# Graph message-passing layer with summed edge messages, residual update and normalisation

A Trainium2 kernel in Tile, and a series of changes to it. Each change is traced through the code, then its result is given.

The kernel walks 200000 edges, sorted by destination, in 261 steps of six 128-edge tiles; each step gathers source rows, forms hidden messages in `edge_part` and `node_part` under PSUM tag `pc`, and `collect` adds them into a 480-column node window `ps` (tag `sums`) and a count row `pn` (tag `cnt`). `UPD` cuts the steps into `K` periods; `close` copies a period's window to SBUF, and `carry` adds the 32 columns at the next period's start offset into that period's window. Each period then passes through `update`, `activated`, `residual`, `evacuate`, `statistics`, `deviation`, `norm` and `store`, spread over later steps by `due` and `earlier`, except that the last period skips `evacuate`. Tracked reads and writes of each tile order the engines, and a slot is given on after the last access to its tile. `checks` raises a flag when the edge list does not fit the fixed periods or windows, and a general path then recomputes every row.

## The inputs

The reference program's inputs, by name, type and shape:

~~~text
x: float32 [12500, 64]
src: int32 [200000]
dst: int32 [200000]
edge_attr_32: float32 [200000, 32]
L0_gnn_mW1: float32 [160, 128]
L0_gnn_mb1: float32 [128]
L0_gnn_mW2: float32 [128, 64]
L0_gnn_mb2: float32 [64]
L0_gnn_uW1: float32 [128, 128]
L0_gnn_ub1: float32 [128]
L0_gnn_uW2: float32 [128, 64]
L0_gnn_ub2: float32 [64]
~~~

## The kernel

This version passes the check below.

~~~python
from contextlib import ExitStack
import numpy as np
import concourse.bass as bass
import concourse.tile as tile
from concourse import mybir
from concourse.masks import make_identity
from concourse._compat import with_exitstack
F32 = mybir.dt.float32
I32 = mybir.dt.int32
AF = mybir.ActivationFunctionType
ALU = mybir.AluOpType
AX = mybir.AxisListType
ET = mybir.EngineType
P = 128
N, D, DE, DH = 12500, 64, 32, 128
E = 200000
EPS = 1e-5
NB = -(-N // P)
NPAD = NB * P
NT = -(-E // P)
SUB = 6
SUP = 12
NSUP = -(-NT // SUP)
NTP = NSUP * SUP
EPAD = NTP * P
NSUB = -(-NT // SUB)
WIN = 32
TPP = -(-NTP // P)
EBULK = TPP * P * P
PADDST = -100000
PADWIN = 1000000
EK, SK = (0, P - DE), (DE, DE + WIN)
ROWB = 9
XG = 10
NCH = 8
HB = NCH // 2
EARLY = NCH * P
GE = 26
BS = 11
UB = 4
NCOL = (-(-N // P) + UB) * P
UN = 448
UW = UN + WIN
ONE = D - 1
LS = 8
def shared(g):
    return next((n for n in (12, 6, 4, 3, 2) if n * 2 * N * P * (g + 1) <= (WIN - 8) * E * NSUP), 1)
def opener(t):
    return t - t % SUP % shared(t // SUP)
def listed(s):
    return sorted({opener(t) for t in range(s * SUB, (s + 1) * SUB)})
LISTS = [t for s in range(NSUP * SUP // SUB) for t in (listed(s) + [listed(s)[-1]] * LS)[:LS]]
XCOLS = NB * P
XBASE = 8320
U8 = mybir.dt.uint8
YBASE = XBASE + 4 * XCOLS
FIRST, GAPS = 16, (3, 2)
COPIED = []
while FIRST + sum(GAPS) * (len(COPIED) // len(GAPS)) + sum(GAPS[:len(COPIED) % len(GAPS)]) < NSUB - 6:
    COPIED.append(FIRST + sum(GAPS) * (len(COPIED) // len(GAPS)) + sum(GAPS[:len(COPIED) % len(GAPS)]))
RNDS = -(-len(COPIED) // len(GAPS))
LAST = 4 * (N - 1)
ACTS, CHUNK = 64, 8
def updates():
    def node(s):
        return N * min(1.0, s * SUB * P / E) ** 2
    at = [0]
    for s in range(1, NSUB):
        if s > at[-1] and node(s + 1) - node(at[-1]) > UN - WIN:
            at.append(s)
    return at
UPD = updates()
UL = min(UB, -(-int(N * (1 - (UPD[-1] * SUB * P / E) ** 2) + WIN) // P)) * P
@with_exitstack
def gnn_kernel(ctx: ExitStack, tc: tile.TileContext, x1T, x, eT, e_rows, src, src_row, dst, dst_row, wlist, wrow, wnext, whalf,
               mW1, mb1, mW2, mb2, uW1, ub1, uW2, ub2, out):
    nc = tc.nc
    const = ctx.enter_context(tc.tile_pool(name="const", bufs=1))
    dram = ctx.enter_context(tc.tile_pool(name="dram", bufs=1, space=bass.MemoryType.DRAM))
    psum = ctx.enter_context(tc.tile_pool(name="psum", bufs=2, space=bass.MemoryType.PSUM))
    A = dram.tile([NPAD, DH], F32, name="tab_a")
    B = dram.tile([NPAD, DH], F32, name="tab_b")
    B0 = dram.tile([EARLY, DH], F32, name="tab_b0")
    BF = mybir.dt.bfloat16
    K = len(UPD)
    xtop = const.tile([P, XCOLS], F32, name="xtop")
    xbot = const.tile([P, XCOLS], F32, name="xbot")
    src_s = const.tile([P, NT], I32, name="src_s")
    wint = const.tile([1, len(LISTS)], I32, name="wint")
    past = const.tile([1, 1], F32, name="past")
    cols = const.tile([RNDS * len(GAPS), 2 * P], I32, name="cols")
    col_a = const.tile([RNDS * len(GAPS), P, 2], I32, name="col_a")
    w1b = const.tile([P, DH], F32, name="w1b")
    b1 = const.tile([P, DH], F32, name="b1")
    sums_s = [const.tile([P, UW], F32, name=f"sums_s{k}") for k in range(2)]
    xw = [const.tile([P, UB * P], F32, name=f"xw{k}") for k in range(2)]
    hT = const.tile([DH, UB * P], F32, name="hTu")
    rhs = [const.tile([P, SUP // 2, DH], F32, name=f"rhs{k}") for k in range(2)]
    operand = [const.tile([P, SUP // 2, P], F32, name=f"l{k}") for k in range(3)]
    w1a = const.tile([P, DH], F32, name="w1a")
    w2 = const.tile([DH, D], F32, name="w2")
    b2c = const.tile([D, 1], F32, name="b2c")
    u1a = const.tile([D, DH], F32, name="u1a")
    uz = const.tile([P, DH], F32, name="uz")
    ub1_s = const.tile([DH, 1], F32, name="ub1_s")
    u2 = const.tile([DH, D], F32, name="u2")
    ux = const.tile([P, D], F32, name="ux")
    w2u = const.tile([DH, DH], F32, name="w2u")
    ident = const.tile([P, P], F32, name="ident")
    eps = const.tile([P, 1], F32, name="eps")
    ones = const.tile([P, 1], F32, name="ones")
    slot_i = const.tile([P, WIN], I32, name="slot_i")
    pidx_i = const.tile([P, 1], I32, name="pidx_i")
    pidx = const.tile([P, 1], F32, name="pidx")
    one = const.tile([P, 1], BF, name="one")
    zero_b = const.tile([P, UW], BF, name="zero_b")
    cpool = ctx.enter_context(tc.tile_pool(name="cpsum", bufs=1, space=bass.MemoryType.PSUM))
    cps = cpool.tile([P, WIN + SUP], F32, name="cps")
    slot = cps[:, :WIN]
    drc = const.tile([P, NT], F32, name="drc")
    flag_i = const.tile([1, 1], I32, name="flag_i")
    usup = const.tile([1, K], I32, name="usup")
    ustep = const.tile([1, K], I32, name="ustep")
    woff = const.tile([1, len(LISTS)], I32, name="woff")
    wh = const.tile([P, NTP // 2], I32, name="wh")
    wa = const.tile([SUP, NSUP], I32, name="wa")
    wb = const.tile([SUP, NSUP], I32, name="wb")
    rows = ctx.enter_context(tc.tile_pool(name="rows", bufs=ROWB))
    xg = {}
    def frees(s):
        a = (XG + 1) // 2 + s - XG - ROWB
        return min(2 * a + 1, XG - 1) if a < (XG + 1) // 2 else XG + a - (XG + 1) // 2
    def tiles(s):
        return range(s * SUB, min((s + 1) * SUB, NT))
    def gathered_tiles(s):
        return tiles(s)[:SUB - 2 * (s in COPIED)]
    def gather(s):
        if s >= XG or s % 2 == 0:
            buf = rows.tile([P, SUB, DH], F32, name="xg")
        else:
            buf = xg[s - 1][0]
        if s < XG:
            a = buf.rearrange("p k (b d) -> p (k b) d", d=D)[:, s % 2 * SUB:(s % 2 + 1) * SUB, :]
        else:
            a = buf.rearrange("p (b k) d -> p k b d", b=2)
        for i, t in enumerate(gathered_tiles(s)):
            nc.gpsimd.indirect_dma_start(
                out=a[:, i, :] if s < XG else a[:, i // 2, i % 2, :], out_offset=None, in_=A[:, :] if s >= XG else x[:, :],
                in_offset=bass.IndirectOffsetOnAxis(ap=src_s[:, t:t + 1], axis=0))
        xg[s] = buf, a
    with tc.tile_pool(name="sup", bufs=2) as sup, tc.tile_pool(name="work", bufs=2) as work, tc.manual_schedule():
        L, S, SB, xs, hs, pcs, sums = {}, {}, {}, {}, {}, {}, {}
        pt = psum.tile([P, SUB // 2, P], F32, name="pt", tag="sums")
        def loadd(g):
            l = operand[g % 3]
            o = g * SUP * P
            dv = dst_row[:, o:o + SUP * P].rearrange("o (k b e) -> o b k e", b=2, e=P)
            for b in range(2):
                q = SK[b]
                nc.sync.dma_start(l[q:q + WIN].bitcast(I32), dv[:, b].broadcast_to([WIN, SUP // 2, P]))
            L[g] = l
        def select(g, at=None):
            nt = min(SUP, NT - g * SUP)
            l = L[g]
            c = WIN + SUP // 2 * (g % 2)
            node = cps[:, c:c + SUP // 2]
            nc.vector.tensor_scalar(node, wh[:, g * SUP // 2:(g + 1) * SUP // 2], pidx, None, op0=ALU.add)
            for r in ([slice(0, P)] if g > 2 else [slice(q, q + WIN) for q in SK]):
                nc.vector.tensor_tensor(l[r], l[r].bitcast(I32),
                                        node[r].unsqueeze(2).broadcast_to([r.stop - r.start, SUP // 2, P]),
                                        op=ALU.is_equal)
            if at is not None:
                joined(at, 1, 3)
            s = sup.tile([P, SUP, WIN], F32, name="sel")
            nc.vector.tensor_tensor(s[:, :nt], slot.unsqueeze(1).broadcast_to([P, nt, WIN]),
                                    drc[:, g * SUP:g * SUP + nt].unsqueeze(2).broadcast_to([P, nt, WIN]),
                                    op=ALU.is_equal)
            S[g] = s
        def counts(g):
            SB[g] = S[g].bitcast(BF).rearrange("p k (w h) -> p k w h", h=2)
        def load(g):
            for b in range(2):
                q = EK[b]
                nc.sync.dma_start(L[g][q:q + DE], eT[g, b])
        def windows(s):
            g = s // (SUP // SUB)
            n = shared(g)
            r = rhs[g % 2]
            tab, last = (B0, EARLY - WIN) if g < GE else (B, N - 1)
            at = [t for t in listed(s) if t < NT]
            skip = sum(t < s * SUB for t in at)
            if skip == len(at):
                return
            _, ws = nc.values_load_multi_w_load_instructions(
                wint[0:1, s * LS:s * LS + len(at)], engines=[ET.SP], min_val=0, max_val=last,
                skip_runtime_bounds_check_because="destinations are node numbers")
            for t, w in list(zip(at, ws))[skip:]:
                k, b = divmod(t % SUP, 2) if n == 1 else (t % SUP // n, 0)
                if n == 1:
                    nc.sync.dma_start(r[SK[b]:SK[b] + WIN, k, :], tab[bass.ds(w, WIN), :])
                else:
                    nc.sync.dma_start(r[SK[0]:SK[1] + WIN, k, :],
                                      tab[bass.ds(w, WIN), :].unsqueeze(0).broadcast_to([2, WIN, DH]))
        def transpose(s):
            a = xg.pop(s)[1]
            xt = work.tile([P, SUB // 2, P], F32, name="xt", bufs=1)
            for k in range(SUB // 2):
                nc.tensor.transpose(pt[:, k, :], a[:, 2 * k:2 * k + 2].rearrange("p k d -> p (k d)"), ident)
            nc.scalar.copy(xt, pt)
            xs[s] = xt
        def columns_list():
            for r in range(len(GAPS)):
                v = src_row[:, ((FIRST + sum(GAPS[:r])) * SUB + SUB - 2) * P:]
                nc.sync.dma_start(cols[r * RNDS:(r + 1) * RNDS],
                                  bass.AP(v.tensor, v.offset, [[sum(GAPS) * SUB * P, RNDS], [1, 2 * P]]))
            cv = cols.rearrange("k (b e) -> k b e", b=2)
            for b, base in enumerate((XBASE, YBASE)):
                nc.vector.tensor_scalar(col_a[:, :, b], cv[:, b], 4.0, float(base), op0=ALU.mult, op1=ALU.add)
        x8, y8 = xtop.bitcast(U8), xbot.bitcast(U8)
        def portion(s, total, unit):
            rate, found = sum(GAPS) / len(GAPS), []
            begin = min(c - 2 - (j + 1) * rate for j, c in enumerate(COPIED[:len(GAPS)]))
            for j, c in enumerate(COPIED):
                lo, hi = (min(-(-int(total * (s + d - begin - j * rate) / rate * 16 + 0.5) // (16 * unit)) * unit, total) for d in (0, 1))
                lo = max(lo, 0)
                if lo < hi:
                    if c not in xc:
                        xc[c] = work.tile([P, P], F32, name="xc")
                    found.append((xc[c], j % len(GAPS) * RNDS + j // len(GAPS), lo, hi))
            return found
        def addresses(k, a, m, engine):
            _, v = nc.values_load_multi_w_load_instructions(
                col_a.rearrange("k e b -> k (e b)")[k:k + 1, 2 * a:2 * m], engines=[engine], min_val=XBASE,
                max_val=YBASE + LAST, skip_runtime_bounds_check_because="sources are node numbers")
            v = [w.with_bounds(min_val=base, max_val=base + LAST, guaranteed_mod_val=0, out_of_modulus=4)
                 for w, base in zip(v, (XBASE, YBASE) * (m - a))]
            return [(e, x8[:, bass.ds(v[2 * (e - a)] - XBASE, 4)], y8[:, bass.ds(v[2 * (e - a) + 1] - YBASE, 4)])
                    for e in range(a, m)]
        def share(todo, part, of):
            n = -(-len(todo) // of)
            todo = todo[part * n:part * n + n]
            while todo:
                o, k, a = todo[0]
                m = min(len([t for t in todo if t[1] == k]), CHUNK // 2)
                todo = todo[m:]
                yield o, k, a, a + 2 * m
        def singly(s, part, of):
            todo = [(o, k, e) for o, k, lo, hi in portion(s, ACTS, 2) for e in range(lo, hi, 2)]
            for o, k, a, m in share(todo, part, of):
                for e, top, bot in addresses(k, a, m, ET.Activation):
                    nc.scalar.activation(o[:, e:e + 1], top.bitcast(F32), AF.Identity, bias=bot.bitcast(F32))
        def joined(s, part, of):
            todo = [(o, k, ACTS + e) for o, k, lo, hi in portion(s, P - ACTS, 2) for e in range(lo, hi, 2)]
            for o, k, a, m in share(todo, part, of):
                for e, top, bot in addresses(k, a, m, ET.DVE):
                    nc.vector.tensor_tensor(o[:, e:e + 1].bitcast(I32), top.bitcast(I32), bot.bitcast(I32),
                                            op=ALU.bitwise_or)
        xc = {}
        def parts(n):
            if n == SUB:
                return [(slice(0, 2), SUB // 2)]
            return [(slice(b, b + 1), (n - b + 1) // 2) for b in range(2) if n > b]
        def edge_part(s):
            n = len(tiles(s))
            g, j = divmod(s, SUP // SUB)
            pc = psum.tile([P, 2, 4, DH], F32, name="pc")[:, :, :SUB // 2]
            for i in range(n):
                k, b = divmod(i, 2)
                q, m = 64 * b, j * SUB // 2 + k
                w = m if shared(g) == 1 else (j * SUB + i) // shared(g)
                copied = s in COPIED and i >= SUB - 2
                nc.tensor.matmul(pc[:, b, k, :], L[g][q:q + 64, m, :], rhs[g % 2][q:q + 64, w, :],
                                 start=s >= XG or k == 0, stop=s >= XG and not copied)
                if copied:
                    nc.tensor.matmul(pc[:, b, k, :], xc[s][q:q + 64], w1a[q:q + 64], start=False, stop=True)
            pcs[s] = pc
        def node_part(s):
            n = len(tiles(s))
            pc = pcs.pop(s)
            h = work.tile([P, 2, SUB // 2, DH], F32, name="h")
            if s < XG:
                xt = xs.pop(s)
                for i in range(n):
                    k, b = divmod(i, 2)
                    q = 64 * b
                    nc.tensor.matmul(pc[:, b, k, :], xt[q:q + 64, k, :], w1a[q:q + 64], start=False,
                                     stop=i + 2 >= n)
                nc.scalar.activation(h, pc, AF.Relu)
            else:
                a = xg.pop(s)[0].rearrange("p (b k) f -> p b k f", b=2)
                if s in COPIED:
                    m = SUB // 2 - 1
                    nc.vector.tensor_tensor(h[:, :, :m], pc[:, :, :m], a[:, :, :m], op=ALU.add)
                    nc.scalar.activation(h[:, :, :m], h[:, :, :m], AF.Relu)
                    nc.scalar.activation(h[:, :, m:], pc[:, :, m:], AF.Relu)
                for b, m in parts(n) if s not in COPIED else []:
                    nc.vector.tensor_tensor(h[:, b, :m], pc[:, b, :m], a[:, b, :m], op=ALU.add)
                    nc.scalar.activation(h[:, b, :m], h[:, b, :m], AF.Relu)
            hs[s] = h
        def opened(u):
            ps = psum.tile([DH, UW], F32, name="sums")
            pn = psum.tile([1, UW], F32, name="cnt", bufs=1)
            nc.tensor.matmul(ps, zero_b[:, :P], zero_b, start=True, stop=False)
            sums[u] = ps, pn
        def collect(s):
            n = len(tiles(s))
            g, j = divmod(s, SUP // SUB)
            k0 = j * SUB
            u = period[s]
            ends = s == NSUB - 1 or period[s + 1] != u
            if s == 0 or period[s - 1] != u:
                opened(u)
            ps, pn = sums[u]
            h = hs.pop(s)
            at = [t for t in listed(s) if t < NT]
            _, ws = nc.values_load_multi_w_load_instructions(
                woff[0:1, s * LS:s * LS + len(at)], engines=[ET.PE], min_val=0, max_val=UW - WIN,
                skip_runtime_bounds_check_because="they are limited to this")
            ws = [ws[at.index(opener(t))] for t in tiles(s)]
            for i in range(n):
                nc.tensor.matmul(ps[:, bass.ds(ws[i], WIN)], h[:, i % 2, i // 2, :], S[g][:, k0 + i, :],
                                 start=False, stop=ends and i == n - 1)
            if s == 0 or period[s - 1] != u:
                nc.tensor.matmul(pn, zero_b[:, 0:1], zero_b, start=True, stop=False)
            for i in range(n):
                nc.tensor.matmul(pn[:, bass.ds(ws[i], WIN)], one, SB[g][:, k0 + i, :, 1], start=False,
                                 stop=ends and i == n - 1)
        def carry(u):
            d = nc.values_load(ustep[0:1, u:u + 1], engines=[ET.PE], min_val=0, max_val=UW - WIN,
                               skip_runtime_bounds_check_because="they are limited to this")
            ps, pn = sums[u]
            nc.tensor.matmul(ps[:, :WIN], ident, sums_s[(u - 1) % 2][:, bass.ds(d, WIN)], start=False, stop=False)
            nc.tensor.matmul(pn[:, :WIN], ident[:, 0:1], xw[(u - 1) % 2][:, bass.ds(d, WIN)], start=False, stop=False)
        def close(u):
            ps, pn = sums.pop(u)
            nc.scalar.copy(sums_s[u % 2], ps)
            nc.scalar.copy(xw[u % 2][0:1, :UW], pn)
        us = {}
        def width(u):
            return UN if u + 1 < K else UL
        def blocks(u):
            return UB if u + 1 < K else UL // P
        def columns(u):
            n0 = nc.values_load(usup[0:1, u:u + 1], engines=[ET.SP], min_val=0, max_val=N - 1,
                                skip_runtime_bounds_check_because="destinations are node numbers")
            nc.sync.dma_start(xw[u % 2][ONE:, :width(u)], x1T[:, bass.ds(n0, width(u))])
            us[u] = n0
        def update(u):
            n = width(u)
            pu = psum.tile([DH, UN], F32, name="pu", tag="pc")[:, :n]
            nc.tensor.matmul(pu, w2u, sums_s[u % 2][:, :n], start=True, stop=False)
            nc.tensor.matmul(pu, uz, xw[u % 2][:, :n], start=False, stop=True)
            pus[u] = pu
        def activated(u):
            nc.scalar.activation(hT[:, :width(u)], pus.pop(u), AF.Relu, bias=ub1_s)
        pus = {}
        def residual(u):
            py = psum.tile([P, UB, D], F32, name="py", tag="pc")
            for i in range(blocks(u)):
                nc.tensor.matmul(py[:, i], xw[u % 2][:, i * P:(i + 1) * P], ux, start=True, stop=False)
                nc.tensor.matmul(py[:, i], hT[:, i * P:(i + 1) * P], u2, start=False, stop=True)
            ys[u] = py
        def evacuate(u):
            y = work.tile([P, UB, D], F32, name="y")
            nc.scalar.copy(y, ys[u])
            ys[u] = y
        def statistics(u):
            st = work.tile([P, UB, nc.vector.BN_STATS_DIM], F32, name="st")
            mv = work.tile([P, UB, nc.vector.BN_AGGR_DIM], F32, name="mv")
            for i in range(blocks(u)):
                nc.vector.bn_stats(out=st[:, i], in_=ys[u][:, i])
            for i in range(blocks(u)):
                nc.vector.bn_aggr(out=mv[:, i], in_=st[:, i])
            mvs[u] = mv
        def deviation(u):
            sd = work.tile([P, UB], F32, name="sd")
            nc.scalar.activation(sd[:, :blocks(u)], mvs[u][:, :blocks(u), 1], AF.Sqrt, bias=eps)
            sds[u] = sd
        def norm(u):
            y, mv, sd = ys.pop(u), mvs.pop(u), sds.pop(u)
            rs = work.tile([P, UB], F32, name="rs")
            nc.vector.reciprocal(rs[:, :blocks(u)], sd[:, :blocks(u)])
            o = work.tile([P, UB, D], F32, name="y") if u + 1 == K else y
            for i in range(blocks(u)):
                nc.vector.tensor_scalar(o[:, i], y[:, i], mv[:, i, 0:1], rs[:, i:i + 1],
                                        op0=ALU.subtract, op1=ALU.mult)
            us[u] = (us[u], o)
        ys, mvs, sds = {}, {}, {}
        def store(u):
            n0, o = us.pop(u)
            nc.sync.dma_start(out[bass.ds(n0, blocks(u) * P), :].rearrange("(c p) d -> p c d", p=P), o[:, :blocks(u)])
        WCH = 1024
        def relative(a, b):
            wbc = work.tile([P, WCH], I32, name="wbc", tag="tb")
            nc.sync.dma_start(dst_s[:, a:b], dst[:, a:b])
            nc.sync.dma_start(wbc[:, :b - a], wrow[:, a:b].broadcast_to([P, b - a]))
            nc.vector.tensor_tensor(drc[:, a:b], dst_s[:, a:b], wbc[:, :b - a], op=ALU.subtract)
        def halves(a, b):
            for h in range(2):
                nc.sync.dma_start(wh[64 * h:64 * h + 64, a:b], whalf[h:h + 1, a:b].broadcast_to([64, b - a]))
        Av, Bv, B0v = (t.rearrange("(c p) f -> p c f", p=P) for t in (A, B, B0))
        full = NB // NCH * NCH * P
        xfull, yfull = (v[:, :full].rearrange("d (c i n) -> d c i n", i=NCH, n=P) for v in (xtop, xbot))
        xchunks = x1T[1:, :full].rearrange("d (c i n) -> d c i n", i=NCH, n=P)
        def spread(c):
            n = min(NCH, NB - c)
            return [(h, min(HB, n - HB * h)) for h in range(2) if n > HB * h]
        def columns_of(h, a, b, queue):
            m = min(b, NB // NCH)
            if m > a:
                queue.dma_start((yfull if h else xfull)[64 * h:64 * h + 64, a:m, HB * h:HB * h + HB],
                                xchunks[:, a:m, HB * h:HB * h + HB])
            if b > m and not h:
                queue.dma_start(xtop[:D, m * NCH * P:], x1T[1:, m * NCH * P:XCOLS])
        def others(a, b):
            nc.sync.dma_start(xfull[:D, a:b, HB:], xchunks[:, a:b, HB:])
            nc.sync.dma_start(yfull[D:, a:b, :HB], xchunks[:, a:b, :HB])
            if b == NB // NCH:
                nc.sync.dma_start(xbot[D:, full:], x1T[1:, full:XCOLS])
        def zeros(i, n):
            w = XCOLS // n
            nc.vector.memset(xtop[D:, i * w:(i + 1) * w], 0.0)
            nc.vector.memset(xbot[:D, i * w:(i + 1) * w], 0.0)
        def products(c, w):
            pb = psum.tile([P, 2, HB, DH], F32, name="pb", tag="pc")
            for i in range(HB):
                for h, m in spread(c):
                    if i < m:
                        nc.tensor.matmul(pb[:, h, i, :], (xbot if h else xtop)[64 * h:64 * h + 64, (c + HB * h + i) * P:(c + HB * h + i + 1) * P],
                                         w[64 * h:64 * h + 64], start=True, stop=True)
            return pb, work.tile([P, 2, HB, DH], F32, name="tb")
        def chunk_a(c):
            pb, tb = products(c, w1a)
            for h, m in spread(c):
                if h:
                    nc.vector.tensor_copy(tb[:, h, :m], pb[:, h, :m])
                else:
                    nc.scalar.copy(tb[:, h, :m], pb[:, h, :m])
            n = min(NCH, NB - c)
            nc.scalar.dma_start(Av[:, c:c + n, :], tb.rearrange("p h i f -> p (h i) f")[:, :n])
        def chunk_b(c, into):
            pb, tb = products(c, w1b)
            n = min(NCH, NB - c)
            pf, tf = (t.rearrange("p h i f -> p (h i) f")[:, :n] for t in (pb, tb))
            nc.vector.tensor_tensor(tf, pf, b1.unsqueeze(1).broadcast_to([P, n, DH]), op=ALU.add)
            for v in into:
                nc.sync.dma_start(v[:, c:c + n, :], tf)
        def offsets():
            nc.vector.memset(usup[:, 0:1], 0)
            wv = wint.rearrange("o (s t) -> o s t", t=LS)
            ov = woff.rearrange("o (s t) -> o s t", t=LS)
            k = 0
            while k < K:
                end = UPD[k + 1:] + [NSUB]
                d = end[0] - UPD[k]
                n = 1
                while k + n < K and k and end[n] - UPD[k + n] == d:
                    n += 1
                if k:
                    nc.vector.tensor_copy(usup[:, k:k + n], wv[:, UPD[k]:UPD[k] + (n - 1) * d + 1:d, 0])
                w, o = (v[:, UPD[k]:UPD[k] + n * d].rearrange("o (n d) t -> o n (d t)", n=n) for v in (wv, ov))
                nc.vector.tensor_tensor(o, w, usup[:, k:k + n].unsqueeze(2).broadcast_to([1, n, d * LS]),
                                        op=ALU.subtract)
                k += n
            nc.vector.tensor_tensor(ustep[:, 1:], usup[:, 1:], usup[:, :-1], op=ALU.subtract)
            for v in (woff[:, :NSUB * LS], ustep[:, 1:]):
                nc.vector.tensor_scalar(v, v, 0.0, float(UW - WIN), op0=ALU.max, op1=ALU.min)
        dst_s = drc.bitcast(I32)
        nc.scalar.dma_start(src_s[:, :64], src[:, :64])
        for h in range(2):
            nc.sync.dma_start(w1a[64 * h:64 * h + D], mW1[0:D, :])
        for a, b in ((0, 1), (1, 3), (3, 7), (7, 13)):
            columns_of(0, a, b, nc.sync)
            columns_of(1, a, b, nc.scalar)
        nc.scalar.dma_start(src_s[:, 64:], src[:, 64:])
        make_identity(nc, ident)
        nc.gpsimd.iota(slot_i, pattern=[[1, WIN]], base=0, channel_multiplier=0)
        nc.gpsimd.iota(pidx_i, pattern=[[0, 1]], base=-SK[0], channel_multiplier=1)
        nc.gpsimd.iota(pidx_i[64:], pattern=[[0, 1]], base=64 - SK[1], channel_multiplier=1)
        for s in range(XG):
            gather(s)
        nc.vector.tensor_copy(slot, slot_i)
        nc.vector.tensor_copy(pidx, pidx_i)
        nc.vector.memset(one, 1.0)
        nc.vector.memset(zero_b, 0.0)
        for t in (*xw, hT):
            nc.vector.memset(t, 0.0)
        nc.sync.dma_start(b1, mb1.rearrange("(o f) -> o f", o=1).broadcast_to([P, DH]))
        for h in range(2):
            nc.sync.dma_start(w1b[64 * h:64 * h + D], mW1[D:2 * D, :])
        nc.sync.dma_start(wint, wlist)
        halves(0, 4 * SUP)
        loadd(0)
        loadd(1)
        for r in rhs:
            for o in EK:
                nc.sync.dma_start(r[o:o + DE], mW1[2 * D:, :].unsqueeze(1).broadcast_to([DE, SUP // 2, DH]))
        for k, c in enumerate(range(0, NB, NCH)):
            chunk_a(c)
            if k == 0:
                chunk_b(0, [B0v, Bv])
            if k == 2:
                w0 = wint[:, :GE * SUP // SUB * LS]
                nc.vector.tensor_scalar(past, w0[:, GE * SUP // SUB * LS - 1:], float(EARLY - WIN), None, op0=ALU.is_gt)
                nc.vector.tensor_scalar(w0, w0, float(EARLY - WIN), None, op0=ALU.min)
                windows(0)
                windows(1)
            if k == 4:
                relative(0, 8 * SUP)
            if k == 6:
                offsets()
            if k == 9:
                select(0)
                load(0)
                counts(0)
        def rest(s):
            if 3 <= s < 9 and s % 2:
                others((s - 3) // 2 * 4, (s - 3) // 2 * 4 + 4)
            if 3 <= s < 11:
                zeros(s - 3, 8)
            if s == 9:
                columns_list()
            if s == 1:
                relative(8 * SUP, 8 * SUP + WCH)
            elif s == 2:
                relative(8 * SUP + WCH, NT)
                halves(4 * SUP, NTP // 2)
            elif s == BS:
                nc.sync.dma_start(wa, wrow.rearrange("o (p c) -> (o p) c", c=NSUP))
                nc.sync.dma_start(wb, wnext.rearrange("o (p c) -> (o p) c", c=NSUP))
                nc.scalar.dma_start(w2, mW2)
                nc.scalar.dma_start(u1a, uW1[D:2 * D, :])
                nc.scalar.dma_start(b2c, mb2.rearrange("(f o) -> f o", o=1))
                nc.vector.memset(uz[:D], 0.0)
                nc.vector.memset(ux[:D], 0.0)
                nc.vector.memset(eps, EPS)
                nc.vector.memset(ones, 1.0)
                nc.vector.tensor_copy(ux[D:], ident[D:, D:])
                nc.scalar.dma_start(uz[D:], uW1[0:D, :])
                nc.scalar.dma_start(ux[ONE:ONE + 1], ub2.rearrange("(o f) -> o f", o=1))
                nc.scalar.dma_start(ub1_s, ub1.rearrange("(f o) -> f o", o=1))
                nc.scalar.dma_start(u2, uW2)
            elif s == BS + 2:
                weights()
                checks()
        def weights():
            pw = psum.tile([D, DH], F32, name="pw", tag="pc")
            nc.tensor.transpose(pw, w2, ident)
            w2T = work.tile([D, DH], F32, name="w2T", bufs=1)
            nc.vector.tensor_copy(w2T, pw)
            pw2 = psum.tile([DH, DH], F32, name="pw2", tag="pc")
            nc.tensor.matmul(pw2, w2T, u1a, start=True, stop=True)
            nc.vector.tensor_copy(w2u, pw2)
            pw3 = psum.tile([1, DH], F32, name="pw3", tag="pc")
            nc.tensor.matmul(pw3, b2c, u1a, start=True, stop=True)
            nc.vector.tensor_copy(uz[0:1, :], pw3)
        def checks():
            mm = work.tile([P, 4], F32, name="mm", bufs=1)
            r = E - (NT - 1) * P
            nc.vector.tensor_reduce(mm[:, 0:1], drc, AX.X, ALU.max)
            nc.vector.tensor_reduce(mm[:, 1:2], drc[:, :NT - 1], AX.X, ALU.min)
            nc.vector.tensor_tensor(mm[:r, 1:2], mm[:r, 1:2], drc[:r, NT - 1:], op=ALU.min)
            back = work.tile([SUP, NSUP], F32, name="back", bufs=1)
            nc.vector.tensor_tensor(back, wb, wa, op=ALU.is_lt)
            nc.vector.memset(mm[:, 2:3], 0.0)
            nc.vector.tensor_reduce(mm[:SUP, 2:3], back, AX.X, ALU.add)
            nc.vector.tensor_scalar(mm[:, 0:1], mm[:, 0:1], float(WIN - 1), None, op0=ALU.is_gt)
            nc.vector.tensor_scalar(mm[:, 1:2], mm[:, 1:2], 0.0, None, op0=ALU.is_lt)
            nc.vector.tensor_reduce(mm[:, 3:4], mm[:, 0:3], AX.X, ALU.add)
            pf = psum.tile([1, 1], F32, name="pf", tag="pc")
            nc.tensor.matmul(pf, mm[:, 3:4], ones, start=True, stop=True)
            uf = work.tile([1, K + 1], F32, name="uf", bufs=1)
            nc.vector.tensor_copy(uf[:, :K], usup)
            nc.vector.memset(uf[:, K:], float(N))
            gap = work.tile([1, K + 1], F32, name="gap", bufs=1)
            nc.vector.tensor_tensor(gap[:, :K], uf[:, 1:], uf[:, :-1], op=ALU.subtract)
            nc.vector.tensor_scalar(gap[:, :K - 1], gap[:, :K - 1], float(UN), None, op0=ALU.is_gt)
            nc.vector.tensor_scalar(gap[:, K - 1:K], gap[:, K - 1:K], float(min(UN, UL)), None, op0=ALU.is_gt)
            nc.vector.tensor_copy(gap[:, K:], past)
            bad = work.tile([1, 1], F32, name="bad", bufs=1)
            nc.vector.tensor_reduce(bad, gap, AX.X, ALU.add)
            nc.vector.tensor_tensor(flag_i, pf, bad, op=ALU.add)
        due = {(UPD[u + 1] if u + 1 < K else NSUB) + 1: u for u in range(K)}
        last = NSUB + 1
        period = [max(u for u in range(K) if UPD[u] <= s) for s in range(NSUB)]
        transpose(0)
        edge_part(0)
        gathered = XG
        chunks = list(range(NCH, NB, NCH))
        for s in range(last + 2):
            g, j = divmod(s, SUP // SUB)
            while gathered < NSUB and frees(gathered) < s:
                gather(gathered)
                gathered += 1
            tail = due.get(s - 1) == K - 1
            def earlier(n):
                return next((u for d, u in due.items() if u + 1 < K and s - d == n - (u + 2 == K and n > 2)), None)
            if tail:
                norm(K - 1)
            if s + 2 < NSUB:
                windows(s + 2)
            if s < NSUB:
                node_part(s)
                joined(s, 0, 3 if j == 0 and g + 1 < NSUP else 2)
            for stage, n in ((evacuate, 2), (statistics, 3), (deviation, 4), (norm, 5)):
                if earlier(n) is not None:
                    stage(earlier(n))
            if 1 <= s <= NSUB:
                collect(s - 1)
            if s + 1 in due:
                close(due[s + 1])
            if j == 0 and g + 1 < NSUP:
                select(g + 1, s)
                load(g + 1)
                counts(g + 1)
            if j == 1 and g + 2 < NSUP:
                loadd(g + 2)
            if chunks and s >= BS and chunks[0] < NCH + NB * (s + 1 - BS) / (SUP // SUB * (GE - 1) - BS):
                chunk_b(chunks.pop(0), [Bv])
            if s in due and due[s] + 1 < K:
                carry(due[s] + 1)
            if s in due:
                update(due[s])
            if s + 1 < NSUB:
                if s + 1 < XG:
                    transpose(s + 1)
                edge_part(s + 1)
            if earlier(1) is not None:
                residual(earlier(1))
            if due.get(s) == K - 1:
                activated(K - 1)
                residual(K - 1)
                statistics(K - 1)
                deviation(K - 1)
            if s + 2 in due:
                columns(due[s + 2])
            rest(s)
            joined(s, 2 if j == 0 and g + 1 < NSUP else 1, 3 if j == 0 and g + 1 < NSUP else 2)
            singly(s, 0, 1)
            if s in due and due[s] + 1 < K:
                activated(due[s])
            if tail:
                store(K - 1)
            if earlier(5) is not None:
                store(earlier(5))
    flag = nc.values_load(flag_i[0:1, 0:1], min_val=0, max_val=2 * EBULK,
                          skip_runtime_bounds_check_because="a count of edges")
    with tc.If(flag > 0), tc.tile_pool(name="gen", bufs=1) as up:
        b2 = up.tile([P, D], F32, name="b2")
        nc.sync.dma_start(b2, mb2.rearrange("(o f) -> o f", o=1).broadcast_to([P, D]))
        ub2_s = up.tile([P, D], F32, name="ub2_s")
        nc.sync.dma_start(ub2_s, ub2.rearrange("(o f) -> o f", o=1).broadcast_to([P, D]))
        u1 = up.tile([P, DH], F32, name="u1")
        nc.sync.dma_start(u1[:D], uW1[D:2 * D, :])
        nc.sync.dma_start(u1[D:], uW1[0:D, :])
        agg = dram.tile([NPAD + P, D], F32, name="agg")
        ZCH = 11
        zero = up.tile([P, ZCH * D], F32, name="zero")
        nc.vector.memset(zero, 0.0)
        for c in range(0, (NPAD + P) // P, ZCH):
            nc.sync.dma_start(agg.rearrange("(p t) d -> p t d", p=P)[:, c:c + ZCH], zero.rearrange("p (t d) -> p t d", d=D))
        wab = up.tile([P, DH], F32, name="wab")
        nc.sync.dma_start(wab, mW1[:2 * D, :])
        we = up.tile([DE, DH], F32, name="we")
        nc.sync.dma_start(we, mW1[2 * D:, :])
        down_i = up.tile([P, P], I32, name="down_i")
        nc.gpsimd.iota(down_i, pattern=[[-1, P]], base=P, channel_multiplier=0)
        down = up.tile([P, P], F32, name="down")
        nc.vector.tensor_copy(down, down_i)
        part_i = up.tile([P, 1], I32, name="part_i")
        nc.gpsimd.iota(part_i, pattern=[[0, 1]], base=NPAD, channel_multiplier=1)
        spare = up.tile([P, 1], F32, name="spare")
        nc.vector.tensor_copy(spare, part_i)
        first = up.tile([P, 1], F32, name="first")
        nc.vector.tensor_scalar(first, spare, -1.0, float(NPAD + P), op0=ALU.mult, op1=ALU.add)
        with tc.For_i(0, NT, 1) as t:
            ix = up.tile([P, 2], I32, name="ix")
            nc.sync.dma_start(ix[:, 0:1], src[:, bass.ds(t, 1)])
            nc.sync.dma_start(ix[:, 1:2], dst[:, bass.ds(t, 1)])
            di = up.tile([P, P], I32, name="di")
            nc.sync.dma_start(di, dst_row[:, bass.ds(t * P, P)].broadcast_to([P, P]))
            er = up.tile([P, DE], F32, name="er")
            nc.sync.dma_start(er, e_rows[bass.ds(t * P, P), :])
            real = up.tile([P, 1], F32, name="real")
            nc.vector.tensor_scalar(real, ix[:, 1:2], 0.0, None, op0=ALU.is_ge)
            safe = up.tile([P, 1], F32, name="safe")
            nc.vector.tensor_scalar(safe, ix[:, 1:2], 0.0, None, op0=ALU.max)
            di2 = up.tile([P, 1], I32, name="di2")
            nc.vector.tensor_copy(di2, safe)
            rows = up.tile([P, 2, D], F32, name="rows")
            for k, i in ((0, ix[:, 0:1]), (1, di2[:, 0:1])):
                nc.gpsimd.indirect_dma_start(out=rows[:, k, :], out_offset=None, in_=x[:, :],
                                             in_offset=bass.IndirectOffsetOnAxis(ap=i, axis=0))
            px = psum.tile([P, P], F32, name="px", tag="sums")
            nc.tensor.transpose(px, rows.rearrange("p k d -> p (k d)"), ident)
            xx = up.tile([P, P], F32, name="xx")
            nc.vector.tensor_copy(xx, px)
            pe = psum.tile([DE, P], F32, name="pe", tag="sums")
            nc.tensor.transpose(pe, er, ident)
            ee = up.tile([DE, P], F32, name="ee")
            nc.vector.tensor_copy(ee, pe)
            pc = psum.tile([P, DH], F32, name="pcg", tag="pc")
            nc.tensor.matmul(pc, xx, wab, start=True, stop=False)
            nc.tensor.matmul(pc, ee, we, start=False, stop=True)
            hb = up.tile([P, DH], F32, name="hb")
            nc.vector.tensor_tensor(hb, pc, b1, op=ALU.add)
            h = up.tile([P, DH], F32, name="hg")
            nc.scalar.activation(h, hb, AF.Relu)
            sel = up.tile([P, P], F32, name="selg")
            nc.vector.tensor_tensor(sel, di, ix[:, 1:2].broadcast_to([P, P]), op=ALU.is_equal)
            wd = up.tile([P, P], F32, name="wd")
            nc.vector.tensor_tensor(wd, sel, down, op=ALU.mult)
            m = up.tile([P, 1], F32, name="m")
            nc.vector.tensor_reduce(m, wd, AX.X, ALU.max)
            lead = up.tile([P, 1], F32, name="lead")
            nc.vector.tensor_tensor(lead, m, first, op=ALU.is_equal)
            nc.vector.tensor_tensor(lead, lead, real, op=ALU.mult)
            row = up.tile([P, 1], F32, name="row")
            nc.vector.tensor_tensor(row, safe, spare, op=ALU.subtract)
            nc.vector.tensor_tensor(row, row, lead, op=ALU.mult)
            io = up.tile([P, 1], I32, name="io")
            nc.vector.tensor_tensor(io, row, spare, op=ALU.add)
            ph = psum.tile([P, P], F32, name="phg", tag="cnt", bufs=1)
            nc.tensor.matmul(ph, h, sel, start=True, stop=True)
            mT = up.tile([P, P], F32, name="mT")
            nc.scalar.copy(mT, ph)
            po = psum.tile([P, D], F32, name="po", tag="sums")
            nc.tensor.matmul(po, sel, b2, start=True, stop=False)
            nc.tensor.matmul(po, mT, w2, start=False, stop=True)
            msg = up.tile([P, D], F32, name="msg")
            nc.vector.tensor_copy(msg, po)
            nc.gpsimd.indirect_dma_start(
                out=agg[:, :], out_offset=bass.IndirectOffsetOnAxis(ap=io[:, 0:1], axis=0),
                in_=msg, in_offset=None, compute_op=ALU.add)
        with tc.For_i(0, NB, 1) as c:
            ax = up.tile([P, 2, D], F32, name="ax")
            nc.sync.dma_start(ax[:, 0, :], agg[bass.ds(c * P, P), :])
            nc.sync.dma_start(ax[:, 1, :], x[bass.ds(c * P, P), :])
            pa = psum.tile([P, P], F32, name="pa", tag="sums")
            nc.tensor.transpose(pa, ax.rearrange("p k d -> p (k d)"), ident)
            aT = up.tile([P, P], F32, name="aT")
            nc.vector.tensor_copy(aT, pa)
            ph = psum.tile([DH, P], F32, name="phu", tag="pc")
            nc.tensor.matmul(ph, u1, aT, start=True, stop=True)
            hT = up.tile([DH, P], F32, name="hT")
            nc.scalar.activation(hT, ph, AF.Relu, bias=ub1_s)
            pu = psum.tile([P, D], F32, name="pug", tag="sums")
            nc.tensor.matmul(pu, hT, u2, start=True, stop=True)
            y = up.tile([P, D], F32, name="y")
            nc.vector.tensor_tensor(y, ax[:, 1], pu, op=ALU.add)
            nc.vector.tensor_tensor(y, y, ub2_s, op=ALU.add)
            st = up.tile([P, nc.vector.BN_STATS_DIM], F32, name="st")
            nc.vector.bn_stats(out=st, in_=y)
            mv = up.tile([P, nc.vector.BN_AGGR_DIM], F32, name="mv")
            nc.vector.bn_aggr(out=mv, in_=st)
            sd = up.tile([P, 1], F32, name="sd")
            nc.scalar.activation(sd, mv[:, 1:2], AF.Sqrt, bias=eps)
            rs = up.tile([P, 1], F32, name="rs")
            nc.vector.reciprocal(rs, sd)
            o = up.tile([P, D], F32, name="o")
            nc.vector.tensor_scalar(o, y, mv[:, 0:1], rs, op0=ALU.subtract, op1=ALU.mult)
            nc.sync.dma_start(out[bass.ds(c * P, P), :], o)
def kernel(x, src, dst, edge_attr_32, L0_gnn_mW1, L0_gnn_mb1, L0_gnn_mW2, L0_gnn_mb2,
           L0_gnn_uW1, L0_gnn_ub1, L0_gnn_uW2, L0_gnn_ub2):
    import concourse.bacc as bacc
    from concourse.bass_utils import run_bass_kernel_spmd
    x, src, dst, edge = (np.asarray(a) for a in (x, src, dst, edge_attr_32))
    xp = np.zeros((NPAD, D), x.dtype)
    xp[:N] = x
    xc = np.zeros((1 + D, NCOL), x.dtype)
    xc[0] = 1
    xc[1:, :N] = x.T
    sp = np.zeros(EPAD, src.dtype)
    sp[:E] = src
    dp = np.full(EBULK, PADDST, dst.dtype)
    dp[:E] = dst
    wp = np.full((1, NTP + 1), PADWIN, dst.dtype)
    ws = [opener(t) if t < NT else t for t in range(NTP + 1)]
    wp[0, :NT] = dst[::P]
    wp = wp[:, ws]
    ep = np.zeros((EPAD, DE), edge.dtype)
    ep[:E] = edge
    arrays = {
        "x1T": xc, "x": xp,
        "eT": ep.reshape(NSUP, SUP // 2, 2, P, DE).transpose(0, 2, 4, 1, 3), "e_rows": ep,
        "src": sp.reshape(-1, P).T[:, :NT],
        "src_row": sp.reshape(1, -1),
        "dst": dp[:EPAD].reshape(-1, P).T[:, :NT],
        "dst_row": dp.reshape(1, EBULK),
        "wlist": wp[:, LISTS],
        "wrow": wp[:, :NTP], "wnext": wp[:, 1:],
        "whalf": wp[0, :NTP].reshape(-1, 2).T,
        "mW1": L0_gnn_mW1, "mb1": L0_gnn_mb1, "mW2": L0_gnn_mW2, "mb2": L0_gnn_mb2,
        "uW1": L0_gnn_uW1, "ub1": L0_gnn_ub1, "uW2": L0_gnn_uW2, "ub2": L0_gnn_ub2,
    }
    arrays = {f"in_{k}": np.ascontiguousarray(v) for k, v in arrays.items()}
    nc = bacc.Bacc("TRN2", target_bir_lowering=False, num_devices=1, dynamic_dma_scratch_size=8192)
    args = [nc.dram_tensor(k, v.shape, mybir.dt.from_np(v.dtype), kind="ExternalInput").ap()
            for k, v in arrays.items()]
    args.append(nc.dram_tensor("out_0", (NCOL, D), F32, kind="ExternalOutput").ap())
    with tile.TileContext(nc) as tc:
        gnn_kernel(tc, *args)
    r = run_bass_kernel_spmd(nc, [arrays], core_ids=[0])
    return r.results[0]["out_0"][:N]
~~~

## The check

Each version is built for the chip and then run in the instruction-level simulator with its race detector on. The run must end, and the outputs must be finite and agree with the reference within bounds. A version can fail by a data race (a PSUM bank conflict among them), a semaphore race, a deadlock, NaN or inf, wrong values, a read of memory that it has not written, or a refusal by the build. The simulator fills memory that was never written with NaN and refuses most reads of bytes that still belong to an earlier tile. Tile gives a tile its slot at its first write; tiles of one tag take their slots in the order in which the code first writes them, while other ready work may be reordered; a deadlock over slots is found when the kernel is built.

## Change 1, to the kernel above

~~~diff
--- before.py
+++ after.py
@@ -68,9 +68,11 @@
     for s in range(1, NSUB):
         if s > at[-1] and node(s + 1) - node(at[-1]) > UN - WIN:
             at.append(s)
-    return at
+    at = [a for a in at if a < NSUB - 32]
+    steps = -(-(NSUB - 3 - at[-1]) // 4)
+    return at + [at[-1] + -(-(NSUB - 3 - at[-1]) * (i + 1) // steps) for i in range(steps)]
 UPD = updates()
-UL = min(UB, -(-int(N * (1 - (UPD[-1] * SUB * P / E) ** 2) + WIN) // P)) * P
+UL = min(UB * P, -(-int(N * (1 - (UPD[-1] * SUB * P / E) ** 2) + WIN // 2) // 64) * 64)
 @with_exitstack
 def gnn_kernel(ctx: ExitStack, tc: tile.TileContext, x1T, x, eT, e_rows, src, src_row, dst, dst_row, wlist, wrow, wnext, whalf,
                mW1, mb1, mW2, mb2, uW1, ub1, uW2, ub2, out):
@@ -317,14 +319,14 @@
                 woff[0:1, s * LS:s * LS + len(at)], engines=[ET.PE], min_val=0, max_val=UW - WIN,
                 skip_runtime_bounds_check_because="they are limited to this")
             ws = [ws[at.index(opener(t))] for t in tiles(s)]
-            for i in range(n):
-                nc.tensor.matmul(ps[:, bass.ds(ws[i], WIN)], h[:, i % 2, i // 2, :], S[g][:, k0 + i, :],
-                                 start=False, stop=ends and i == n - 1)
             if s == 0 or period[s - 1] != u:
                 nc.tensor.matmul(pn, zero_b[:, 0:1], zero_b, start=True, stop=False)
             for i in range(n):
                 nc.tensor.matmul(pn[:, bass.ds(ws[i], WIN)], one, SB[g][:, k0 + i, :, 1], start=False,
                                  stop=ends and i == n - 1)
+            for i in range(n):
+                nc.tensor.matmul(ps[:, bass.ds(ws[i], WIN)], h[:, i % 2, i // 2, :], S[g][:, k0 + i, :],
+                                 start=False, stop=ends and i == n - 1)
         def carry(u):
             d = nc.values_load(ustep[0:1, u:u + 1], engines=[ET.PE], min_val=0, max_val=UW - WIN,
                                skip_runtime_bounds_check_because="they are limited to this")
@@ -333,13 +335,13 @@
             nc.tensor.matmul(pn[:, :WIN], ident[:, 0:1], xw[(u - 1) % 2][:, bass.ds(d, WIN)], start=False, stop=False)
         def close(u):
             ps, pn = sums.pop(u)
+            nc.scalar.copy(xw[u % 2][0:1, :UW], pn)
             nc.scalar.copy(sums_s[u % 2], ps)
-            nc.scalar.copy(xw[u % 2][0:1, :UW], pn)
         us = {}
         def width(u):
             return UN if u + 1 < K else UL
         def blocks(u):
-            return UB if u + 1 < K else UL // P
+            return UB if u + 1 < K else -(-UL // P)
         def columns(u):
             n0 = nc.values_load(usup[0:1, u:u + 1], engines=[ET.SP], min_val=0, max_val=N - 1,
                                 skip_runtime_bounds_check_because="destinations are node numbers")
@@ -348,8 +350,8 @@
         def update(u):
             n = width(u)
             pu = psum.tile([DH, UN], F32, name="pu", tag="pc")[:, :n]
-            nc.tensor.matmul(pu, w2u, sums_s[u % 2][:, :n], start=True, stop=False)
-            nc.tensor.matmul(pu, uz, xw[u % 2][:, :n], start=False, stop=True)
+            nc.tensor.matmul(pu, uz, xw[u % 2][:, :n], start=True, stop=False)
+            nc.tensor.matmul(pu, w2u, sums_s[u % 2][:, :n], start=False, stop=True)
             pus[u] = pu
         def activated(u):
             nc.scalar.activation(hT[:, :width(u)], pus.pop(u), AF.Relu, bias=ub1_s)
@@ -419,8 +421,8 @@
                 nc.sync.dma_start(xbot[D:, full:], x1T[1:, full:XCOLS])
         def zeros(i, n):
             w = XCOLS // n
-            nc.vector.memset(xtop[D:, i * w:(i + 1) * w], 0.0)
-            nc.vector.memset(xbot[:D, i * w:(i + 1) * w], 0.0)
+            for t in (xtop[D:], xbot[:D]):
+                nc.scalar.activation(t[:, i * w:(i + 1) * w], ident[:D, 0:1].broadcast_to([D, w]), AF.Copy, scale=0.0)
         def products(c, w):
             pb = psum.tile([P, 2, HB, DH], F32, name="pb", tag="pc")
             for i in range(HB):
@@ -582,6 +584,9 @@
             nc.vector.tensor_tensor(flag_i, pf, bad, op=ALU.add)
         due = {(UPD[u + 1] if u + 1 < K else NSUB) + 1: u for u in range(K)}
         last = NSUB + 1
+        n = UPD[K - 1]
+        at_end = {n: [(evacuate, K - 3), (statistics, K - 3)], n + 1: [(deviation, K - 3), (norm, K - 3), (store, K - 3)],
+                  n + 2: [(stage, K - 2) for stage in (evacuate, statistics, deviation, norm, store)]}
         period = [max(u for u in range(K) if UPD[u] <= s) for s in range(NSUB)]
         transpose(0)
         edge_part(0)
@@ -594,7 +599,7 @@
                 gathered += 1
             tail = due.get(s - 1) == K - 1
             def earlier(n):
-                return next((u for d, u in due.items() if u + 1 < K and s - d == n - (u + 2 == K and n > 2)), None)
+                return next((u for d, u in due.items() if u + 2 < K and s - d == n and (n < 2 or u + 3 < K)), None)
             if tail:
                 norm(K - 1)
             if s + 2 < NSUB:
@@ -602,6 +607,9 @@
             if s < NSUB:
                 node_part(s)
                 joined(s, 0, 3 if j == 0 and g + 1 < NSUP else 2)
+            if s in at_end:
+                for stage, u in at_end[s]:
+                    stage(u)
             for stage, n in ((evacuate, 2), (statistics, 3), (deviation, 4), (norm, 5)):
                 if earlier(n) is not None:
                     stage(earlier(n))
@@ -619,7 +627,7 @@
                 chunk_b(chunks.pop(0), [Bv])
             if s in due and due[s] + 1 < K:
                 carry(due[s] + 1)
-            if s in due:
+            if s in due and due[s] + 2 != K:
                 update(due[s])
             if s + 1 < NSUB:
                 if s + 1 < XG:
@@ -627,6 +635,10 @@
                 edge_part(s + 1)
             if earlier(1) is not None:
                 residual(earlier(1))
+            if s == UPD[K - 1]:
+                update(K - 2)
+            if s == UPD[K - 1] + 1:
+                residual(K - 2)
             if due.get(s) == K - 1:
                 activated(K - 1)
                 residual(K - 1)
@@ -637,8 +649,10 @@
             rest(s)
             joined(s, 2 if j == 0 and g + 1 < NSUP else 1, 3 if j == 0 and g + 1 < NSUP else 2)
             singly(s, 0, 1)
-            if s in due and due[s] + 1 < K:
+            if s in due and due[s] + 2 < K:
                 activated(due[s])
+            if s == UPD[K - 1]:
+                activated(K - 2)
             if tail:
                 store(K - 1)
             if earlier(5) is not None:
~~~

This change replaces the last entries of `UPD` with an evenly spaced tail, sizes `UL` in steps of 64, reorders several matmuls and copies, zeroes through the scalar engine, and reschedules the last two non-final periods. Two things are to be checked: whether the `pc` tag can serve every `edge_part` while `py` of `K - 3` awaits `evacuate`, and whether `UL` and `blocks` cover the last period's nodes.

`updates` keeps the entries below 229, ending at 225, and appends 229, 233, 236, 240, 244, 247, 251, 255 and 258, so `K` is 34. `due` of `K - 3` is 256, and `earlier(1)` issues `residual(K - 3)` at step 257, behind `edge_part(258)`. Those two tiles fill the two `pc` slots. At step 258 `node_part(258)` reads one, `at_end` calls `evacuate` on the other, and only then do `edge_part(259)` and `update(K - 2)` write new tiles. No `edge_part` falls between the write of `py` and its copy, and `activated(K - 2)` reads `pu` before step 259 writes again.

The last period begins at step 258, where `updates` counts 12500 * (258 * 768 / 200000)^2 = 12269 nodes, which leaves 231. `UL` rounds 246 up to 256, and `-(-UL // P)` gives two blocks. `columns`, `activated` and `store` thus handle 256 rows, past `N - 1`. `checks` compares `N` minus the last `usup` with the same 256 and sends a larger gap to the general path.

Verdict: it passes the check.

Result: the version passed the check.

## Change 2, on top of change 1

This one passes the check and is taken as given; some later changes start from it.

~~~diff
--- before.py
+++ after.py
@@ -69,10 +69,10 @@
         if s > at[-1] and node(s + 1) - node(at[-1]) > UN - WIN:
             at.append(s)
     at = [a for a in at if a < NSUB - 32]
-    steps = -(-(NSUB - 3 - at[-1]) // 4)
-    return at + [at[-1] + -(-(NSUB - 3 - at[-1]) * (i + 1) // steps) for i in range(steps)]
+    steps = -(-(NSUB - 2 - at[-1]) // 4)
+    return at + [at[-1] + -(-(NSUB - 2 - at[-1]) * (i + 1) // steps) for i in range(steps)]
 UPD = updates()
-UL = min(UB * P, -(-int(N * (1 - (UPD[-1] * SUB * P / E) ** 2) + WIN // 2) // 64) * 64)
+UL = min(UB * P, -(-int(N * (1 - (UPD[-1] * SUB * P / E) ** 2) + WIN) // 64) * 64)
 @with_exitstack
 def gnn_kernel(ctx: ExitStack, tc: tile.TileContext, x1T, x, eT, e_rows, src, src_row, dst, dst_row, wlist, wrow, wnext, whalf,
                mW1, mb1, mW2, mb2, uW1, ub1, uW2, ub2, out):
@@ -357,10 +357,11 @@
             nc.scalar.activation(hT[:, :width(u)], pus.pop(u), AF.Relu, bias=ub1_s)
         pus = {}
         def residual(u):
-            py = psum.tile([P, UB, D], F32, name="py", tag="pc")
+            py = psum.tile([P, UB, D], F32, name="py", tag="sums" if u + 2 == K else "pc")
             for i in range(blocks(u)):
-                nc.tensor.matmul(py[:, i], xw[u % 2][:, i * P:(i + 1) * P], ux, start=True, stop=False)
-                nc.tensor.matmul(py[:, i], hT[:, i * P:(i + 1) * P], u2, start=False, stop=True)
+                nc.tensor.matmul(py[:, i], xw[u % 2][:, i * P:(i + 1) * P], ux, start=i == 0, stop=False)
+            for i in range(blocks(u)):
+                nc.tensor.matmul(py[:, i], hT[:, i * P:(i + 1) * P], u2, start=False, stop=i + 1 == blocks(u))
             ys[u] = py
         def evacuate(u):
             y = work.tile([P, UB, D], F32, name="y")
@@ -584,9 +585,6 @@
             nc.vector.tensor_tensor(flag_i, pf, bad, op=ALU.add)
         due = {(UPD[u + 1] if u + 1 < K else NSUB) + 1: u for u in range(K)}
         last = NSUB + 1
-        n = UPD[K - 1]
-        at_end = {n: [(evacuate, K - 3), (statistics, K - 3)], n + 1: [(deviation, K - 3), (norm, K - 3), (store, K - 3)],
-                  n + 2: [(stage, K - 2) for stage in (evacuate, statistics, deviation, norm, store)]}
         period = [max(u for u in range(K) if UPD[u] <= s) for s in range(NSUB)]
         transpose(0)
         edge_part(0)
@@ -604,18 +602,24 @@
                 norm(K - 1)
             if s + 2 < NSUB:
                 windows(s + 2)
+            if s == UPD[K - 1]:
+                for stage in (evacuate, statistics, deviation, norm, store):
+                    stage(K - 3)
+                collect(s - 1)
+                for stage in (close, update, activated, residual, evacuate):
+                    stage(K - 2)
+            if s == UPD[K - 1] + 1:
+                for stage in (statistics, deviation, norm, store):
+                    stage(K - 2)
             if s < NSUB:
                 node_part(s)
                 joined(s, 0, 3 if j == 0 and g + 1 < NSUP else 2)
-            if s in at_end:
-                for stage, u in at_end[s]:
-                    stage(u)
             for stage, n in ((evacuate, 2), (statistics, 3), (deviation, 4), (norm, 5)):
                 if earlier(n) is not None:
                     stage(earlier(n))
-            if 1 <= s <= NSUB:
+            if 1 <= s <= NSUB and s != UPD[K - 1]:
                 collect(s - 1)
-            if s + 1 in due:
+            if s + 1 in due and s != UPD[K - 1]:
                 close(due[s + 1])
             if j == 0 and g + 1 < NSUP:
                 select(g + 1, s)
@@ -635,10 +639,6 @@
                 edge_part(s + 1)
             if earlier(1) is not None:
                 residual(earlier(1))
-            if s == UPD[K - 1]:
-                update(K - 2)
-            if s == UPD[K - 1] + 1:
-                residual(K - 2)
             if due.get(s) == K - 1:
                 activated(K - 1)
                 residual(K - 1)
@@ -651,8 +651,6 @@
             singly(s, 0, 1)
             if s in due and due[s] + 2 < K:
                 activated(due[s])
-            if s == UPD[K - 1]:
-                activated(K - 2)
             if tail:
                 store(K - 1)
             if earlier(5) is not None:
~~~

## Change 3, on top of change 1

~~~diff
--- before.py
+++ after.py
@@ -357,10 +357,11 @@
             nc.scalar.activation(hT[:, :width(u)], pus.pop(u), AF.Relu, bias=ub1_s)
         pus = {}
         def residual(u):
-            py = psum.tile([P, UB, D], F32, name="py", tag="pc")
+            py = psum.tile([P, UB, D], F32, name="py", tag="sums" if u + 2 == K else "pc")
             for i in range(blocks(u)):
-                nc.tensor.matmul(py[:, i], xw[u % 2][:, i * P:(i + 1) * P], ux, start=True, stop=False)
-                nc.tensor.matmul(py[:, i], hT[:, i * P:(i + 1) * P], u2, start=False, stop=True)
+                nc.tensor.matmul(py[:, i], xw[u % 2][:, i * P:(i + 1) * P], ux, start=i == 0, stop=False)
+            for i in range(blocks(u)):
+                nc.tensor.matmul(py[:, i], hT[:, i * P:(i + 1) * P], u2, start=False, stop=i + 1 == blocks(u))
             ys[u] = py
         def evacuate(u):
             y = work.tile([P, UB, D], F32, name="y")
~~~

This change puts `py` of `K - 2` under tag `sums` and issues all `ux` matmuls of `residual` before the `u2` matmuls, with `start` only on the first. Two things are to be checked: whether blocks after the first overwrite old PSUM data and then accumulate, and whether a `sums` slot is available for `py` while `sums[K - 1]` is open.

One `py` takes 4 * 64 * 4 = 1024 bytes per partition and lies in the first bank of its slot, and each matmul writes all 128 partitions. The Trainium skill (PSUM — Partial Sum Buffer) says that the opening matmul clears the written bits of the whole bank on the quadrants it writes, and that a later one overwrites where the bit is clear and adds where it is set. `start=i == 0` clears the bank once; blocks 1 to 3 find clear bits and overwrite, and the `u2` matmuls find set bits and add. Matmuls complete in program order, and `stop=i + 1 == blocks(u)` closes the group on its last one.

`sums` has two slots. `close(K - 2)` at step 258 copies `ps` of `K - 2` out. `ps` of `K - 1` is first written by `collect(258)` at step 259, and `py` of `K - 2` follows it in the same step. One open window and one `py` fill two slots, and this loop writes no further `sums` tile, so nothing waits on them.

Verdict: it passes the check.

Result: the version passed the check.

## Change 4, on top of change 2

~~~diff
--- before.py
+++ after.py
@@ -341,7 +341,7 @@
         def width(u):
             return UN if u + 1 < K else UL
         def blocks(u):
-            return UB if u + 1 < K else -(-UL // P)
+            return UB if u + 1 < K else UL // P
         def columns(u):
             n0 = nc.values_load(usup[0:1, u:u + 1], engines=[ET.SP], min_val=0, max_val=N - 1,
                                 skip_runtime_bounds_check_because="destinations are node numbers")
~~~

This change makes `blocks` return `UL // P`, rounded down, for the last period instead of rounding up. Two things are to be checked: whether `blocks(K - 1) * P` rows reach every node from `usup[K - 1]` to `N - 1`, and whether `statistics`, `deviation`, `norm` and `store` of `K - 1` read only blocks that have been written.

In the version it starts from, `UPD[K - 1]` is 259, where `updates` counts 12500 * (259 * 768 / 200000)^2 = 12364 nodes. That leaves 136, and `UL` rounds 167 up to 192. `UL // P` is 192 // 128 = 1, so `residual` fills one block and `store(K - 1)` writes 128 rows, about 12364 to 12491. `checks` compares the gap of 136 with `min(UN, UL)` = 192, so the general path is not entered for it.

Rows from about 12492 to 12499 keep what `store(K - 2)` wrote: 512 rows from about 12080. In that window they are columns near 412, inside `width` 448, but period `K - 2` sums only steps 256 to 258, whose edges end near node 12364. The zero matmul in `opened` left those columns at 0, so these rows are normalised without their messages: finite and wrong.

The second place holds. `statistics`, `deviation`, `norm` and `store` all use `blocks(K - 1)` = 1 and read only block 0, which is written. About the last eight rows come out wrong.

Verdict: it gives wrong values.

Result: the version gave wrong values.

~~~text
output 0 (12500, 64): relative error 2.288e-02 (under 2e-2 is asked for); farthest at (12496, 18): -1.4514683485031128 for 1.2507878541946411
~~~

## Change 5, to the kernel above

~~~diff
--- before.py
+++ after.py
@@ -419,8 +419,8 @@
                 nc.sync.dma_start(xbot[D:, full:], x1T[1:, full:XCOLS])
         def zeros(i, n):
             w = XCOLS // n
-            nc.vector.memset(xtop[D:, i * w:(i + 1) * w], 0.0)
-            nc.vector.memset(xbot[:D, i * w:(i + 1) * w], 0.0)
+            for t in (xtop[D:], xbot[:D]):
+                nc.scalar.activation(t[:, i * w:(i + 1) * w], ident[:D, 0:1].broadcast_to([D, w]), AF.Copy, scale=0.0)
         def products(c, w):
             pb = psum.tile([P, 2, HB, DH], F32, name="pb", tag="pc")
             for i in range(HB):
~~~

This change has `zeros` write the unused halves of `xtop` and `xbot` with scalar-engine copies of `ident[:D, 0:1]` scaled by 0.0 instead of vector memsets. Two things are to be checked: whether each element written has the all-zero bits that the `bitwise_or` in `joined` needs, and whether `ident` is written before these copies and all slices are zeroed before `singly` and `joined` read them.

`ident` holds only 0 and 1, and the activation gives no bias. The Trainium skill (ScalarE: Activation LUTs) describes the result as `func(scale * in + bias)`; with `scale=0.0` both 1 * 0.0 and 0 * 0.0 are +0.0, since no input is negative or non-finite. The word of +0.0 has 32 zero bits, so `bitwise_or` in `joined` returns the other operand unchanged, and the bias addition in `singly` adds zero.

`make_identity(nc, ident)` stands ahead of the step loop, and each copy reads `ident` under a tracked read-after-write. `rest` calls `zeros(s - 3, 8)` for steps 3 to 10; a slice is 12544 / 8 = 1568 columns, and eight of them cover `XCOLS`. In `portion` the value `begin` is min(16 - 2 - 2.5, 19 - 2 - 5) = 11.5. At step 10 the upper limit is still negative, so the first non-empty portion is at step 11, after the last slice. `products` reads only `xtop` rows 0 to 63 and `xbot` rows 64 to 127, so no earlier reader meets the unwritten halves.

Verdict: it passes the check.

Result: the version passed the check.

## Change 6, on top of change 2

~~~diff
--- before.py
+++ after.py
@@ -603,8 +603,6 @@
             if s + 2 < NSUB:
                 windows(s + 2)
             if s == UPD[K - 1]:
-                for stage in (evacuate, statistics, deviation, norm, store):
-                    stage(K - 3)
                 collect(s - 1)
                 for stage in (close, update, activated, residual, evacuate):
                     stage(K - 2)
~~~

This change removes the loop that calls `evacuate`, `statistics`, `deviation`, `norm` and `store` for `K - 3` at `s == UPD[K - 1]`. Two things are to be checked: whether the stages selected through `earlier` still carry `K - 3` from `residual` to `store`, and whether the `pc` slot of its `py` is released before `update(K - 2)` writes `pu`.

With `K` = 34 the boundaries end in 248, 252, 256, 259. `earlier` selects a period only under `u + 2 < K and s - d == n and (n < 2 or u + 3 < K)`. For `u = K - 3` the term `u + 3 < K` reads 34 < 34, so only `n` = 1 matches: `residual(K - 3)` runs at step 258, and no remaining call passes `K - 3` to `evacuate`, `statistics`, `deviation`, `norm` or `store`.

By the count in `updates` the periods begin at nodes 11336, 11705 and 12080 for `K - 4`, `K - 3` and `K - 2`. `store(K - 4)` writes 512 rows, up to about 11847, and `store(K - 2)` starts at 12080. About 232 rows of `out` between them get no write and keep the NaN fill. The gap of 375 is below `UN`, so `checks` does not send it to the general path. The rows of `store(K - 4)` from about 11705 on are also wrong, but finite.

The slot does not block: that `py` has only `residual`'s eight matmuls as accessors, is released after them, and `pu` of `K - 2` takes a `pc` slot at step 259.

Verdict: it produces NaN or inf.

Result: the version produced NaN or inf.

~~~text
output 0 (12500, 64): relative error nan (under 2e-2 is asked for); farthest at (11846, 0): nan for -1.4195386171340942; 14208 of 800000 elements are not finite
~~~

## Change 7, on top of change 3

~~~diff
--- before.py
+++ after.py
@@ -341,7 +341,7 @@
         def width(u):
             return UN if u + 1 < K else UL
         def blocks(u):
-            return UB if u + 1 < K else -(-UL // P)
+            return UB if u + 1 < K else UL // P
         def columns(u):
             n0 = nc.values_load(usup[0:1, u:u + 1], engines=[ET.SP], min_val=0, max_val=N - 1,
                                 skip_runtime_bounds_check_because="destinations are node numbers")
@@ -350,8 +350,8 @@
         def update(u):
             n = width(u)
             pu = psum.tile([DH, UN], F32, name="pu", tag="pc")[:, :n]
-            nc.tensor.matmul(pu, uz, xw[u % 2][:, :n], start=True, stop=False)
-            nc.tensor.matmul(pu, w2u, sums_s[u % 2][:, :n], start=False, stop=True)
+            nc.tensor.matmul(pu, w2u, sums_s[u % 2][:, :n], start=True, stop=False)
+            nc.tensor.matmul(pu, uz, xw[u % 2][:, :n], start=False, stop=True)
             pus[u] = pu
         def activated(u):
             nc.scalar.activation(hT[:, :width(u)], pus.pop(u), AF.Relu, bias=ub1_s)
~~~

This change makes `blocks` round `UL / P` down for the last period and has `update` issue the `w2u` matmul before the `uz` matmul. Two things are to be checked: whether `UL // P` blocks cover every node of period `K - 1`, and whether the `start` and `stop` flags in `update` still form one accumulation into `pu` after `close` has filled `sums_s` and `xw`.

In the version it starts from, `UPD[K - 1]` is 258, and `updates` counts 12269 nodes before it, which leaves 231. `UL` rounds 246 up to a multiple of 64 and is 256, exactly two blocks, so `UL // P` is 256 // 128 = 2, the same as rounding up. `residual`, `statistics`, `norm` and `store` cover 256 rows, past `N - 1`, and `checks` compares the real remainder with the same 256.

`update` writes `pu[:, :n]` with `n` of 448 or 256, within one bank of 512 fp32. The `w2u` matmul has `start=True` and overwrites all `n` columns on 128 partitions; the `uz` matmul has `start=False, stop=True` and adds to those same columns. That is one group, opened by the first and closed by the second, and a sum of two terms does not depend on which comes first. `close` writes `xw` and `sums_s` earlier in program order, for `K - 2` within step 258. Tracked read-after-write holds `w2u` for the `sums_s` copy and `uz` for the `xw` copy and the load in `columns`.

Verdict: it passes the check.

Result: the version passed the check.
